# A change to a kernel

A Trainium2 kernel in raw Bass. Each change is traced through the code before it is run; then its result is given, and at the end why.

## The inputs

From the reference program:

~~~python
kernel_name = 'mk_sandwich_d1_jaxref_r8_e0248d'
_drawn_inputs = setup_inputs
def setup_inputs(seed: int=0):
    np.random.seed(seed)
    _w = jnp.asarray
    def _L0_attn_setup():
        import jax, jax.numpy as jnp
        import numpy as np
        B, T, C = (4, 512, 128)
        key = jax.random.key(seed)
        ks = jax.random.split(key, 6)
        s = 1.0 / np.sqrt(C)
        x = jax.random.normal(ks[0], (B, T, C), dtype=jnp.float32)
        Wi = jax.random.uniform(ks[1], (C, C), jnp.float32, -s, s)
        bi = jax.random.uniform(ks[2], (C,), jnp.float32, -s, s)
        Wr = jax.random.uniform(ks[3], (C, C), jnp.float32, -s, s)
        br = jax.random.uniform(ks[4], (C,), jnp.float32, -s, s)
        cap_lambda = jax.random.uniform(ks[5], (1,), jnp.float32, 0.9, 0.999)
        return {'x': x, 'Wi': Wi, 'bi': bi, 'Wr': Wr, 'br': br, 'cap_lambda': cap_lambda}
    _L0_attn_in = _L0_attn_setup()
    def _L0_ffn_setup():
        import jax, jax.numpy as jnp
        import numpy as np
        E = 32
        K = 4
        H = 128
        I = 96
        ROUTED_SCALING_FACTOR = 1.0
        key = jax.random.key(seed)
        k0, k1, k2, k3, k4, k5 = jax.random.split(key, 6)
        return {'hidden_states': jax.random.normal(k0, (1, 256, H), jnp.float32), 'gate_w': jax.random.normal(k1, (E, H), jnp.float32) * 0.02, 'w1': jax.random.normal(k2, (E, H, I), jnp.float32) * 0.02, 'w3': jax.random.normal(k3, (E, H, I), jnp.float32) * 0.02, 'w2': jax.random.normal(k4, (E, I, H), jnp.float32) * 0.02, 'e_bias': jax.random.normal(k5, (E,), jnp.float32) * 0.02}
    _L0_ffn_in = _L0_ffn_setup()
    _d = {'L0_attn_x': _L0_attn_in['x'], 'L0_attn_Wi': _L0_attn_in['Wi'], 'L0_attn_bi': _L0_attn_in['bi'], 'L0_attn_Wr': _L0_attn_in['Wr'], 'L0_attn_br': _L0_attn_in['br'], 'L0_attn_cap_lambda': _L0_attn_in['cap_lambda'], 'L0_ffn_gate_w': _L0_ffn_in['gate_w'], 'L0_ffn_w1': _L0_ffn_in['w1'], 'L0_ffn_w3': _L0_ffn_in['w3'], 'L0_ffn_w2': _L0_ffn_in['w2'], 'L0_ffn_e_bias': _L0_ffn_in['e_bias']}
    _x0 = _d['L0_attn_x']
    _d['L0_attn_x'] = jax.random.normal(jax.random.fold_in(jax.random.key(seed), 1), (16, 256, 128), dtype=_x0.dtype)
    del _x0
    return _d
def setup_inputs(seed=0):
    import zlib
    import numpy as np
    out = dict(_drawn_inputs(seed))
    spreads = {}
    factors = {'L0_attn_br': 4.451}
    for name, (base, spread) in spreads.items():
        noise = np.random.default_rng([zlib.crc32(name.encode()), seed]).standard_normal(out[name].shape)
        drawn = base * np.exp(spread * noise) if base else spread * noise
        out[name] = jnp.asarray(drawn.astype(out[name].dtype))
    for name, factor in factors.items():
        out[name] = (out[name] * factor).astype(out[name].dtype)
    return out
~~~

## The kernel

This version passes the check below. Parts that the changes do not touch are left out, as marked.

~~~python
from contextlib import ExitStack
import concourse.bass as bass
from concourse import mybir
ALU = mybir.AluOpType
ACT = mybir.ActivationFunctionType
AX_X = mybir.AxisListType.X
F32 = mybir.dt.float32
BF16 = mybir.dt.bfloat16
F16 = mybir.dt.float16
U32 = mybir.dt.uint32
I32 = mybir.dt.int32
P = 128
EPS = 1e-5
K = 4
GT = 4
# ... lines 16 to 22 stand in the diff
    TILES = B * T // P
    G = TILES // GT
    GH = G // HALVES
# ... lines 26 to 33 left out
    with ExitStack() as ctx:
        def sb(name, shape, dt=F32):
            return ctx.enter_context(nc.sbuf_tensor(name, shape, dt))
        def sem(name):
            return ctx.enter_context(nc.semaphore(name))
        bank = [ctx.enter_context(nc.psum_tensor(f"bank{i}", [P, 512], F32)) for i in range(8)]
        ps_xnT, ps_zi, ps_zr, ps_h, ps_x2T, ps_logit, ps_pos = bank[:7]
        ps_setup = bank[7]
        ps_xbT, ps_gu, ps_aT, ps_y = (bank[2 * i:2 * i + 2] for i in range(4))
        wi_raw, wr_raw, gate_raw = sb("wi_raw", [P, C]), sb("wr_raw", [P, C]), sb("gate_raw", [E, C])
        wiT, wrT, gateT = sb("wiT", [C, P]), sb("wrT", [C, P]), sb("gateT", [C, E])
        w13_h, w13_l = sb("w13_h", [C, E, 2, I], F16), sb("w13_l", [C, E, 2, I], F16)
        w2_h, w2_l = sb("w2_h", [I, E, C], F16), sb("w2_l", [I, E, C], F16)
        wmax, wtop = sb("wmax", [P, 2]), sb("wtop", [1, 2])
# ... lines 48 to 50 left out
        bias_i, bias_r, decay = sb("bias_i", [P, 1]), sb("bias_r", [P, 1]), sb("decay", [P, 6])
        ebias = sb("ebias", [P, E])
        ident = sb("ident", [P, P])
# ... lines 54 to 60 stand in the diff
        row_xs, row_ys = sb("row_xs", [P, TILES * K], U32), sb("row_ys", [P, TILES * K], U32)
# ... lines 62 to 67 stand in the diff
        sth, mvh, stdh = sb("sth", [P, GT, 6]), sb("mvh", [P, GT, 2]), sb("stdh", [P, GT])
# ... lines 69 to 79 stand in the diff
        cum, past, past_n = sb("cum", [P, E]), sb("past", [P, E]), sb("past_n", [P, E])
        ones_e = sb("ones_e", [P, E])
        tcol = sb("tcol", [P, 8])
# ... lines 83 to 90 left out
        act_h, act_l = sb("act_h", [P, 2, 2, I], F16), sb("act_l", [P, 2, 2, I], F16)
        aT, yb = sb("aT", [I, 2, 2, 2, P], F16), sb("yb", [P, 2, 2, C])
        yk = [sb(f"yk{h}", [P, TH, K, C]) for h in range(HALVES)]
# ... lines 94 to 110 stand in the diff
        s_fill = [sem(f"s_fill{h}") for h in range(HALVES)]
        s_tail = [sem(f"s_tail{h}") for h in range(HALVES)]
        s_xb = [[sem(f"s_xb{h}_{u}") for u in range(SLOTS)] for h in range(HALVES)]
        s_ys = [[sem(f"s_ys{h}_{p}") for p in range(2)] for h in range(HALVES)]
        b_xT, b_xh, b_xl, b_gu, b_tanh, b_silu, b_act, b_ah, b_al, b_aT, b_aTc, b_y, b_yc = (
            [sem(f"{n}{h}") for h in range(HALVES)] for n in (
                "b_xT", "b_xh", "b_xl", "b_gu", "b_tanh", "b_silu", "b_act", "b_ah", "b_al", "b_aT", "b_aTc", "b_y", "b_yc"))
# ... lines 118 to 124 stand in the diff
                eng.wait_ge(s, n)
        def wait_apart(eng, s, n):
            if not isinstance(n, int):
                eng.to_reg(n)
            eng.wait_ge(s_const, 2)
            eng.wait_ge(s, n)
# ... lines 131 to 143 left out
        def _(sp):
# ... lines 145 to 168 left out
            def blocks(h, most_before):
# ... lines 170 to 180 left out
                def step(q, stored):
                    rows = four(row_of[h], q * SLOTS + SLOTS, top)
                    for p in range(2):
                        sp.wait_ge(b_xT[h], q * 2 + p + 1)
                        for u in (2 * p, 2 * p + 1):
                            load(rows[u], u)
                        if stored is not None:
                            store(stored, p)
                rows = four(row_of[h], 0, top)
# ... lines 190 to 206 left out
            for h in range(HALVES):
                for g in range(h * GH, h * GH + GH):
                    sp.wait_ge(c_fin, g + 1)
                    sp.dma_start(out_rows[:, g * GT:(g + 1) * GT, :], x_sb[:, g * GT:(g + 1) * GT, :]).then_inc(s_out, 16)
            sp.wait_ge(s_out, 16 * G)
        @block.gpsimd
        def _(pool):
            pool.memset(zeros[:], 0.0).then_inc(s_const, 1)
            pool.memset(ident[:], 0.0).then_inc(s_z0, 1)
# ... lines 216 to 222 stand in the diff
            pool.memset(wmax[:], 0.0)
            pool.iota(iota_e[:], pattern=[[1, E]], base=0, channel_multiplier=0, allow_small_or_imprecise_dtypes=True)
            pool.iota(region_e[:], pattern=[[REGION, E]], base=0, channel_multiplier=0, allow_small_or_imprecise_dtypes=True)
# ... lines 226 to 229 left out
            pool.affine_select(out=before[:], in_=before[:], compare_op=ALU.is_ge, fill=0.0, base=-1,
                               pattern=[[1, P]], channel_multiplier=-1).then_inc(s_const, 1)
            for h in range(HALVES):
                for g in range(h * GH, h * GH + GH):
                    pool.wait_ge(v_row, g + 1)
# ... lines 235 to 242 left out
            for h in range(HALVES):
# ... lines 244 to 247 left out
                pool.wait_ge(v_pack, (h + 1) * GH)
                for g in range(h * GH, h * GH + GH):
                    for j in range(GT):
                        for k in range(K):
                            pool.indirect_dma_start(
# ... lines 253 to 273 stand in the diff
            act.wait_ge(l_act, 2)
            act.activation(decay[:, 3:4], decay[:, 2:3], ACT.Ln, bias=1.0).then_inc(s_decay, 1)
            act.mul(bias_i[:], bias_i[:], 0.5)
            act.mul(bias_r[:], bias_r[:], 0.5).then_inc(s_bias, 1)
# ... lines 278 to 301 stand in the diff
                act.activation(stdh[:], mvh[:, :, 1], ACT.Sqrt, bias=eps_c[:]).then_inc(a_stdh, 1)
# ... lines 303 to 317 stand in the diff
                    std_first(s + 1)
                if mix:
# ... lines 320 to 336 stand in the diff
            step(G + 1, False, False, False, True)
            for h in range(HALVES):
                most = steps_value(act, h)
# ... lines 340 to 343 left out
                def slot(t, p, on):
# ... lines 345 to 357 left out
                    if on[1]:
                        act.wait_ge(b_gu[h], t)
                        act.activation(act_t[:, o, :, :], ps_gu[o][:, 0:4 * I].rearrange(
                            "t (b w i) -> t b w i", b=2, w=2)[:, :, 0, :], ACT.Tanh, scale=wscale[:, 2:3]).then_inc(b_tanh[h], 1)
                for t in range(6):
                    slot(t, t % 2, stages(t))
                with act.Fori(1, most + 1) as q:
                    for p in range(2):
# ... lines 366 to 484 stand in the diff
                    n[0] += 1
                    ins.then_inc(l_tab, 1)
                    dve.wait_ge(l_tab, n[0])
                dve.wait_ge(pe_cnt, h + 1)
                link(dve.tensor_copy(cnt[:], ps_pos[:, 128:128 + E]))
                if h + 1 < HALVES:
                    dve.wait_ge(v_seen, (h + 1) * GH)
                    dve.memset(seen[:], 0.0).then_inc(v_seen, 1)
# ... lines 493 to 512 left out
                dve.tensor_copy(row_of[h][:], ps_setup[0:1, P:2 * P]).then_inc(v_tab, 1)
                link(dve.tensor_tensor(past[:], cum[:], nblk[:], ALU.subtract))
                link(dve.scalar_tensor_tensor(out=pack[:], in0=past[:], scalar=float(P), in1=region_e[:],
                                              op0=ALU.mult, op1=ALU.subtract))
                for g in range(h * GH, (h + 1) * GH):
                    link(dve.tensor_tensor(picked[:], hot_all[:, g * GT:(g + 1) * GT, :, :],
                                           pack[:].unsqueeze(1).unsqueeze(1).to_broadcast([P, GT, K, E]), ALU.mult))
                    link(dve.tensor_reduce(wsel[:], picked[:], AX_X, ALU.add))
# ... lines 521 to 541 stand in the diff
                dve.tensor_reduce(wmax[0:I, 1:2], w2_raw.rearrange("i e c -> i (e c)"), AX_X, ALU.max,
                                  apply_absolute_value=True).then_inc(v_wmax, 1)
            def weights_scale():
                n = [0]
                def link(ins):
                    n[0] += 1
                    ins.then_inc(v_wrow, 1)
                    dve.wait_ge(v_wrow, n[0])
                dve.wait_ge(pe_wmax, 1)
# ... lines 551 to 559 left out
                dve.tensor_copy(wscale[:, 0:4], ps_setup[:, 0:4]).then_inc(v_wscale, 1)
            def weights_rest():
                dve.wait_ge(v_wscale, 1)
                for part, (lo, hi, raw) in enumerate(((w13_l[:], w13_h[:], w13_raw), (w2_l[:], w2_h[:], w2_raw))):
                    dve.wait_ge(a_wh, part + 1)
                    rows = raw.shape[0]
# ... lines 566 to 587 stand in the diff
                if h:
                    for p in range(2):
                        wait_apart(dve, s_ys[0][p], most_before * 16 + 48)
                most_before = most
                def slot(t, q, p, on):
                    gu = ps_gu[p][:, 0:4 * I].rearrange("t (b w i) -> t b w i", b=2, w=2)
                    if on[2]:
                        dve.wait_ge(b_tanh[h], t - 1)
                        dve.scalar_tensor_tensor(out=silu2[:, p, :, :], in0=act_t[:, p, :, :], scalar=1.0,
                                                 in1=gu[:, :, 0, :], op0=ALU.add, op1=ALU.mult).then_inc(b_silu[h], 1)
# ... lines 598 to 615 left out
                with dve.Fori(1, most + 1) as q:
                    for p in range(2):
                        slot(q * 2 + 4 + p, q, p, stages())
                for t in range(4):
# ... lines 620 to 630 stand in the diff
                for k in range(K):
                    for j in range(GT):
                        t = g * GT + j
                        y = yk[h][:, t - h * TH, k, :]
                        if k == 0:
                            ins = dve.tensor_scalar(mix[:, b, j, :], y, wt_all[:, t, 0:1], None, ALU.mult)
                        else:
# ... lines 638 to 650 stand in the diff
                dve.wait_ge(s_fin, GT * (g + 1))
                dve.tensor_tensor(x_sb[:, g * GT:(g + 1) * GT, :], mix[:, b, :, :], x_sb[:, g * GT:(g + 1) * GT, :],
                                  ALU.add).then_inc(c_fin, 1)
            dve.tensor_scalar(wt_all[:], wt_all[:], wscale[:, 3:4], None, ALU.mult).then_inc(v_wt, 1)
            dve.wait_ge(v_wt, G + 1)
# ... lines 656 to 661 left out
        def _(pe):
            pe.wait_ge(s_const, 2)
            pe.wait_ge(s_wmix, 48)
            pe.transpose(ps_setup[:, 0:P], wi_raw[:], ident[:])
            pe.transpose(ps_setup[:, P:2 * P], wr_raw[:], ident[:])
# ... lines 667 to 673 stand in the diff
                ins.then_inc(pe_xnT, 1)
                pe.wait_ge(a_xnT, g + 1)
                pe.matmul(ps_zi[:], wiT[:], xnT[:], start=True, stop=True)
                pe.matmul(ps_zr[:], wrT[:], xnT[:], start=True, stop=True).then_inc(pe_z, 1)
            def mixed(g):
                pe.wait_ge(v_scan, g + 1)
                for j in range(GT):
# ... lines 681 to 687 stand in the diff
                ins.then_inc(pe_x2T, 1)
                pe.wait_ge(a_x2T, g + 1)
                for j in range(GT):
                    ins = pe.matmul(ps_logit[:, j * E:(j + 1) * E], xn2T[:, j * P:(j + 1) * P], gateT[:],
                                    start=True, stop=True)
                ins.then_inc(pe_logit, 1)
            def positions(g, reset):
                pe.wait_ge(v_mask, g + 1)
                ge(pe, v_seen, g + reset)
                for j in range(GT):
                    dst = ps_pos[:, j * E:(j + 1) * E]
                    pe.matmul(dst, ones[:], seen[:], start=True, stop=False)
                    for i in range(j):
                        pe.matmul(dst, ones[:], mask[:, i, :], start=False, stop=False)
                    ins = pe.matmul(dst, before[:], mask[:, j, :], start=False, stop=True)
                ins.then_inc(pe_pos, 1)
            def tables(h):
                pe.wait_ge(v_seen, (h + 1) * GH + h)
                pe.matmul(ps_pos[:, 128:128 + E], ones[:], seen[:], start=True, stop=True).then_inc(pe_cnt, 1)
# ... lines 707 to 736 stand in the diff
            for h in range(HALVES):
                most = steps_value(pe, h)
                if h:
# ... lines 740 to 779 left out
                def step(t, q, on0, on1):
                    e_y = back_experts(expert_of[h], q * SLOTS, E - 1) if on1[4] else [None] * 4
                    at = 0 if isinstance(q, int) and q == -2 else q * SLOTS + 6
                    e_gu = gu_experts(expert_of[h], at, E - 1)
                    if isinstance(q, int) and q == -2:
                        e_gu = [None] * 2 + e_gu[0:2]
                    slot(t, q, 0, on0, e_gu[0:2], e_y[0:2])
                    slot(t + 1, q, 1, on1, e_gu[2:4], e_y[2:4])
# ... lines 788 to 812 left out
    for kind, rows in (("xs", (experts + 1) * (tokens + P)), ("ys", blocks * P)):
# ... lines 814 to 817 left out
~~~

## The check

Each version is built for the chip and then run in the instruction-level simulator with its race detector on. The run must end, and the outputs must be finite and agree with the reference within bounds. A version can fail by a data race, a semaphore race, a deadlock, NaN or inf, wrong values, a read of memory that it has not written, or a refusal by the build. The simulator fills memory that was never written with NaN and refuses most reads of bytes that still belong to an earlier tile. The race detector takes semaphore waits and drains, with what follows from them, as order. Queue order serves between TensorE's matmuls and transposes, except in the row-tile case below; on another engine it does not order a compute instruction's write after an earlier compute instruction's read, whatever the distance. It also counts as data races, when nothing orders them, two engines on one PSUM bank and 32-partition quadrant, reads included; two matmuls from different row tiles of one tiling mode into one bank and quadrant; and two Pool instructions in which different Q7 cores both read or both write the same 16 partitions, the cores being counted from each operand's start partition. A wait on an engine's compute instruction covers its earlier compute instructions. Most reads of SBUF or PSUM bytes last written under another tensor's name are refused, padding included.

## Change 1, to the kernel above

~~~diff
--- before.py
+++ after.py
@@ -16,7 +16,6 @@
 HALVES = 2
 SLOTS = 4
 DVE_TABLES = 26
-DVE_ROUTE = 15
 def sandwich_kernel(nc: bass.Bass, x, Wi, bi, Wr, br, cap, gate_w, w1, w3, w2, e_bias, out, xs, ys):
     B, T, C = x.shape
     E, _, I = w1.shape
@@ -54,7 +53,7 @@
         before = sb("before", [P, P], BF16)
         ones = sb("ones", [P, P], BF16)
         iota_e, region_e, iota_p = sb("iota_e", [P, E]), sb("region_e", [P, E]), sb("iota_p", [P, 1])
-        eps_c, neg_half = sb("eps_c", [P, 1]), sb("neg_half", [P, GT])
+        eps_c = sb("eps_c", [P, 1])
         zeros = sb("zeros", [P, P])
         x_sb = sb("x_sb", [P, TILES, C])
         xn2_all = sb("xn2_all", [P, TILES, C])
@@ -62,6 +61,7 @@
         row_f = sb("row_f", [P, TILES, K])
         wt_all = sb("wt_all", [P, TILES, K])
         st1, mv1, std1 = sb("st1", [P, GT, 6]), sb("mv1", [P, GT, 2]), sb("std1", [P, GT])
+        shift1, shifth, shift2 = (sb(n, [P, GT]) for n in ("shift1", "shifth", "shift2"))
         rstd1, xn, xnT = sb("rstd1", [P, GT]), sb("xn", [P, GT, C]), sb("xnT", [C, GC])
         ti, tr, at, at2, bq = (sb(n, [P, GC]) for n in ("ti", "tr", "at", "at2", "bq"))
         gated, gx, hT = sb("gated", [P, GC]), sb("gx", [P, GC]), sb("hT", [P, GC])
@@ -69,11 +69,12 @@
         rstdh, hn = sb("rstdh", [P, GT]), sb("hn", [P, GT, C])
         st2, mv2, std2 = sb("st2", [P, GT, 6]), sb("mv2", [P, GT, 2]), sb("std2", [P, GT])
         rstd2, xn2, xn2T = sb("rstd2", [P, GT]), sb("xn2", [P, GT, C]), sb("xn2T", [C, GC])
-        th, score, biased = sb("th", [P, GT, E]), sb("score", [P, GT, E]), sb("biased", [P, GT, E])
+        th, ebias_half, biased = sb("th", [P, GT, E]), sb("ebias_half", [P, E]), sb("biased", [P, GT, E])
         top, top_i, top_f = sb("top", [P, GT, 8]), sb("top_i", [P, GT, 8], U32), sb("top_f", [P, GT, K])
         hot_all, picked = sb("hot_all", [P, TILES, K, E], BF16), sb("picked", [P, GT, K, E])
         mask, seen, add4 = sb("mask", [P, GT, E], BF16), sb("seen", [P, E], BF16), sb("add4", [P, E])
         pos = sb("pos", [P, GT, E])
+        chosen, wscore = sb("chosen", [P, GT, K, E]), sb("wscore", [P, GT, K])
         wsel, wsum, winv = sb("wsel", [P, GT, K]), sb("wsum", [P, GT]), sb("winv", [P, GT])
         cnt, cnt_up, nblk_i, nblk = sb("cnt", [P, E]), sb("cnt_up", [P, E], I32), sb("nblk_i", [P, E], I32), sb("nblk", [P, E])
         pack = sb("pack", [P, E])
@@ -94,17 +95,24 @@
         w13_raw = yk[1][:].rearrange("p t k c -> p (t k c)")[:, 0:E * 2 * I].rearrange("p (e w i) -> p e w i", e=E, w=2)
         w2_raw = yk[0][:].rearrange("p t k c -> p (t k c)")[0:I, 0:E * C].rearrange("p (e c) -> p e c", e=E)
         mix = sb("mix", [P, 2, GT, C])
-        st3, mv3, ve3, rstd3 = sb("st3", [P, GT, 6]), sb("mv3", [P, 2, GT, 2]), sb("ve3", [P, 2, GT]), sb("rstd3", [P, 2, GT])
+        st3, mv3, std3, rstd3 = sb("st3", [P, GT, 6]), sb("mv3", [P, 2, GT, 2]), sb("std3", [P, 2, GT]), sb("rstd3", [P, 2, GT])
         s_wmix, s_wexp, s_small, s_x = sem("s_wmix"), sem("s_wexp"), sem("s_small"), sem("s_x")
+        v_ebias = sem("v_ebias")
         s_const, s_z0, s_setT, s_wT, s_bias, s_decay = (sem(n) for n in (
             "s_const", "s_z0", "s_setT", "s_wT", "s_bias", "s_decay"))
-        v_var1, a_std1, v_xn, pe_xnT, a_xnT, pe_z, a_at, a_gate, v_gated, v_scan, pe_h = (sem(n) for n in (
-            "v_var1", "a_std1", "v_xn", "pe_xnT", "a_xnT", "pe_z", "a_at", "a_gate", "v_gated", "v_scan", "pe_h"))
-        v_varh, a_stdh, v_x1, v_var2, a_std2 = (sem(n) for n in ("v_varh", "a_stdh", "v_x1", "v_var2", "a_std2"))
-        v_xn2, pe_x2T, a_x2T, a_x2c, pe_logit, a_th, v_mask, pe_pos, v_row, v_wt, v_seen = (sem(n) for n in (
-            "v_xn2", "pe_x2T", "a_x2T", "a_x2c", "pe_logit", "a_th", "v_mask", "pe_pos", "v_row", "v_wt", "v_seen"))
-        l_ln1, l_scan, l_x1, l_route, l_act, l_tab, l_mix = (sem(n) for n in (
-            "l_ln1", "l_scan", "l_x1", "l_route", "l_act", "l_tab", "l_mix"))
+        v_var1, a_std1, v_rstd1, v_shift1, a_xn, pe_xnT, a_xnT, pe_z, a_t, a_at, a_at2, a_gate = (sem(n) for n in (
+            "v_var1", "a_std1", "v_rstd1", "v_shift1", "a_xn", "pe_xnT", "a_xnT", "pe_z", "a_t", "a_at", "a_at2", "a_gate"))
+        v_gated, v_gx, v_scan, pe_h = (sem(n) for n in ("v_gated", "v_gx", "v_scan", "pe_h"))
+        v_sth, v_varh, a_stdh, v_rstdh, v_shifth, a_hn, v_x1, v_st2, v_var2, a_std2, v_st1 = (sem(n) for n in (
+            "v_sth", "v_varh", "a_stdh", "v_rstdh", "v_shifth", "a_hn", "v_x1", "v_st2", "v_var2", "a_std2", "v_st1"))
+        v_rstd2, v_shift2, a_xn2, pe_x2T, a_x2T, a_x2c, pe_logit, a_th = (sem(n) for n in (
+            "v_rstd2", "v_shift2", "a_xn2", "pe_x2T", "a_x2T", "a_x2c", "pe_logit", "a_th"))
+        v_biased, v_top, v_top_i, v_top_f, v_hot, v_mask, v_add4, v_seen = (sem(n) for n in (
+            "v_biased", "v_top", "v_top_i", "v_top_f", "v_hot", "v_mask", "v_add4", "v_seen"))
+        v_chosen, v_wsel, v_wscore, v_wsum, v_winv, v_wt = (sem(n) for n in (
+            "v_chosen", "v_wsel", "v_wscore", "v_wsum", "v_winv", "v_wt"))
+        pe_pos, v_pos, v_picked, v_rowf, v_row = (sem(n) for n in ("pe_pos", "v_pos", "v_picked", "v_rowf", "v_row"))
+        l_act, l_tab, l_mix = (sem(n) for n in ("l_act", "l_tab", "l_mix"))
         s_scat = [sem(f"s_scat{h}") for h in range(HALVES)]
         v_pack = sem("v_pack")
         pe_cnt, v_tcol, pe_tab, v_tab = sem("pe_cnt"), sem("v_tcol"), sem("pe_tab"), sem("v_tab")
@@ -118,7 +126,7 @@
         v_wmax, pe_wmax, v_wrow, pe_wrow, v_wscale, a_wh, v_wl = (sem(n) for n in (
             "v_wmax", "pe_wmax", "v_wrow", "pe_wrow", "v_wscale", "a_wh", "v_wl"))
         s_yk = [sem("s_yk0"), sem("s_yk1")]
-        c_ve, c_pow, s_fin, c_fin = sem("c_ve"), sem("c_pow"), sem("s_fin"), sem("c_fin")
+        c_ve, c_std, c_rstd, s_fin, c_fin = (sem(n) for n in ("c_ve", "c_std", "c_rstd", "s_fin", "c_fin"))
         s_out = sem("s_out")
         def ge(eng, s, n):
             if not isinstance(n, int) or n > 0:
@@ -216,7 +224,6 @@
             pool.memset(before[:], 1.0).then_inc(s_z0, 1)
             pool.memset(ones[:], 1.0)
             pool.memset(eps_c[:], EPS)
-            pool.memset(neg_half[:], -0.5)
             pool.memset(ones_e[:], 1.0)
             pool.memset(seen[:], 0.0)
             pool.memset(ones_row[:], 1.0)
@@ -253,21 +260,13 @@
                                 out=yk[h][:, g * GT + j - h * TH, k, :], out_offset=None, in_=ys[h],
                                 in_offset=bass.IndirectOffsetOnAxis(ap=row_ys[:, (g * GT + j) * K + k:(g * GT + j) * K + k + 1], axis=0),
                             ).then_inc(s_yk[g % 2], 16)
-                    if g == G - 1:
-                        for p in (g - 1, g):
-                            pool.wait_ge(c_ve, p + 1)
-                            pool.tensor_tensor(out=rstd3[:, p % 2, :], in0=ve3[:, p % 2, :], in1=neg_half[:],
-                                               op=ALU.pow).then_inc(c_pow, 1)
-                    elif g:
-                        pool.wait_ge(c_ve, g)
-                        pool.tensor_tensor(out=rstd3[:, (g - 1) % 2, :], in0=ve3[:, (g - 1) % 2, :], in1=neg_half[:],
-                                           op=ALU.pow).then_inc(c_pow, 1)
         @block.scalar
         def _(act):
+            act.wait_ge(s_small, 64)
+            act.wait_ge(s_wmix, 48)
             act.dma_start(w13_raw[:, :, 0, :], w1.rearrange("e h i -> h e i")).then_inc(s_wexp, 16)
             act.dma_start(w13_raw[:, :, 1, :], w3.rearrange("e h i -> h e i")).then_inc(s_wexp, 16)
             act.dma_start(w2_raw, w2.rearrange("e i h -> i e h")).then_inc(s_wexp, 16)
-            act.wait_ge(s_small, 64)
             act.activation(decay[:, 1:2], decay[:, 0:1], ACT.Abs).then_inc(l_act, 1)
             act.wait_ge(l_act, 1)
             act.activation(decay[:, 2:3], decay[:, 1:2], ACT.Exp, scale=-1.0).then_inc(l_act, 1)
@@ -278,24 +277,32 @@
             act.wait_ge(s_bias, 1)
             act.wait_ge(s_decay, 2)
             act.wait_ge(s_const, 2)
+            def norm(out, source, rstd, shift):
+                for j in range(GT):
+                    ins = act.activation(out[:, j, :], source(j), ACT.Identity, bias=shift[:, j:j + 1], scale=rstd[:, j:j + 1])
+                return ins
             def mixer(g):
+                act.wait_ge(v_shift1, g + 1)
+                ge(act, pe_xnT, g)
+                norm(xn, lambda j: x_sb[:, bass.ds(g * GT + j, 1), :].rearrange("p a c -> p (a c)"),
+                     rstd1, shift1).then_inc(a_xn, 1)
                 act.wait_ge(pe_xnT, g + 1)
                 ge(act, v_gated, g)
                 ge(act, pe_z, g)
                 act.copy(xnT[:], ps_xnT[:]).then_inc(a_xnT, 1)
                 act.wait_ge(pe_z, g + 1)
                 act.activation(ti[:], ps_zi[:], ACT.Tanh, bias=bias_i[:], scale=0.5)
-                act.activation(tr[:], ps_zr[:], ACT.Tanh, bias=bias_r[:], scale=0.5).then_inc(l_act, 1)
-                act.wait_ge(l_act, g * 2 + 3)
+                act.activation(tr[:], ps_zr[:], ACT.Tanh, bias=bias_r[:], scale=0.5).then_inc(a_t, 1)
+                act.wait_ge(a_t, g + 1)
                 ge(act, v_scan, g)
                 act.activation(at[:], tr[:], ACT.Exp, bias=decay[:, 5:6], scale=decay[:, 5:6]).then_inc(a_at, 1)
                 act.wait_ge(a_at, g + 1)
-                act.activation(at2[:], at[:], ACT.Square).then_inc(l_act, 1)
+                act.activation(at2[:], at[:], ACT.Square).then_inc(a_at2, 1)
             def std_first(g):
                 act.wait_ge(v_var1, g + 1)
                 act.activation(std1[:], mv1[:, :, 1], ACT.Sqrt, bias=eps_c[:]).then_inc(a_std1, 1)
             def root(g):
-                act.wait_ge(l_act, g * 2 + 4)
+                act.wait_ge(a_at2, g + 1)
                 act.activation(bq[:], at2[:], ACT.Sqrt, bias=decay[:, 4:5], scale=-0.25).then_inc(a_gate, 1)
             def std_mixed(g):
                 act.wait_ge(v_varh, g + 1)
@@ -303,15 +310,26 @@
             def std_second(g):
                 act.wait_ge(v_var2, g + 1)
                 act.activation(std2[:], mv2[:, :, 1], ACT.Sqrt, bias=eps_c[:]).then_inc(a_std2, 1)
+            def norm_mixed(g):
+                act.wait_ge(v_shifth, g + 1)
+                norm(hn, lambda j: ps_h[:, j * P:(j + 1) * P], rstdh, shifth).then_inc(a_hn, 1)
+            def norm_second(g):
+                act.wait_ge(v_shift2, g + 1)
+                ge(act, pe_x2T, g)
+                ge(act, a_x2c, g)
+                norm(xn2, lambda j: x_sb[:, bass.ds(g * GT + j, 1), :].rearrange("p a c -> p (a c)"),
+                     rstd2, shift2).then_inc(a_xn2, 1)
             def router(g):
                 act.wait_ge(pe_x2T, g + 1)
                 ge(act, pe_logit, g)
                 act.copy(xn2T[:], ps_x2T[:]).then_inc(a_x2T, 1)
+                act.wait_ge(a_xn2, g + 1)
                 act.copy(xn2_all[:, bass.ds(g * GT, GT), :], xn2[:]).then_inc(a_x2c, 1)
                 act.wait_ge(pe_logit, g + 1)
+                ge(act, v_chosen, g)
                 act.activation(th[:].rearrange("p j e -> p (j e)"), ps_logit[:, 0:GT * E], ACT.Tanh,
                                scale=0.5).then_inc(a_th, 1)
-            def step(s, mix, nxt, old, route):
+            def step(s, mix, nxt, old, sec):
                 if mix:
                     mixer(s)
                 if nxt:
@@ -320,17 +338,20 @@
                     root(s)
                 if old:
                     std_mixed(s - 1)
-                if route:
+                if sec:
                     std_second(s - 2)
+                    norm_second(s - 2)
+                if old:
+                    norm_mixed(s - 1)
+                if sec:
                     router(s - 2)
             std_first(0)
-            step(0, True, True, False, False)
-            step(1, True, True, True, False)
-            step(2, True, True, True, True)
+            for s in range(4):
+                step(s, True, True, s >= 1, s >= 2)
             act.wait_ge(v_wscale, 1)
             act.activation(w13_h[:], w13_raw, ACT.Identity, scale=wscale[:, 0:1]).then_inc(a_wh, 1)
             act.activation(w2_h[:], w2_raw, ACT.Identity, scale=wscale[0:I, 1:2]).then_inc(a_wh, 1)
-            with act.Fori(3, G - 1) as s:
+            with act.Fori(4, G - 1) as s:
                 step(s, True, True, True, True)
             step(G - 1, True, False, True, True)
             step(G, False, False, True, True)
@@ -366,119 +387,161 @@
                         slot(q * 2 + 4 + p, p, stages())
                 for t in range(4):
                     slot(most * 2 + 6 + t, t % 2, stages(left=t))
+            for g in range(G):
+                act.wait_ge(c_ve, g + 1)
+                act.activation(std3[:, g % 2, :], mv3[:, g % 2, :, 1], ACT.Sqrt, bias=eps_c[:]).then_inc(c_std, 1)
         @block.vector
         def _(dve):
-            dve.wait_ge(s_small, 64)
-            dve.memset(decay[:, 4:5], 0.25)
-            dve.wait_ge(s_decay, 1)
-            dve.scalar_tensor_tensor(out=decay[:, 5:6], in0=decay[:, 0:1], scalar=0.0, in1=decay[:, 3:4],
-                                     op0=ALU.max, op1=ALU.add).then_inc(l_tab, 1)
-            dve.wait_ge(l_tab, 1)
-            dve.tensor_scalar(decay[:, 5:6], decay[:, 5:6], -4.0, None, ALU.mult).then_inc(s_decay, 1)
-            dve.wait_ge(s_setT, 1)
-            dve.tensor_copy(wiT[:], ps_setup[:, 0:P])
-            dve.tensor_copy(wrT[:], ps_setup[:, P:2 * P])
-            dve.tensor_copy(gateT[:], ps_setup[:, 2 * P:2 * P + E]).then_inc(s_wT, 1)
-            dve.wait_ge(s_const, 2)
-            def stats(source, st, mv, link, n):
+            def bn(source, st):
                 for j in range(GT):
                     ins = dve.bn_stats(st[:, j, :], source(j))
-                ins.then_inc(link, 1)
-                wait_apart(dve, link, n)
+                return ins
+            def aggregate(st, mv):
                 for j in range(GT):
                     ins = dve.bn_aggr(mv[:, j, :], st[:, j, :])
                 return ins
+            def x_tile(g):
+                return lambda j: x_sb[:, bass.ds(g * GT + j, 1), :].rearrange("p a c -> p (a c)")
             def stats_first(g):
                 wait_apart(dve, s_x, 16 * (g + 1))
-                stats(lambda j: x_sb[:, bass.ds(g * GT + j, 1), :].rearrange("p a c -> p (a c)"),
-                      st1, mv1, l_ln1, g * 2 + 1).then_inc(v_var1, 1)
-            def norm_first(g):
-                dve.wait_ge(a_std1, g + 1)
-                dve.reciprocal(rstd1[:], std1[:]).then_inc(l_ln1, 1)
-                dve.wait_ge(l_ln1, g * 2 + 2)
-                ge(dve, pe_xnT, g)
-                for j in range(GT):
-                    ins = dve.tensor_scalar(xn[:, j, :], x_sb[:, bass.ds(g * GT + j, 1), :].rearrange("p a c -> p (a c)"),
-                                            mv1[:, j, 0:1], rstd1[:, j:j + 1], ALU.subtract, ALU.mult)
-                ins.then_inc(v_xn, 1)
+                bn(x_tile(g), st1).then_inc(v_st1, 1)
+            def var_first(g):
+                wait_apart(dve, v_st1, g + 1)
+                ge(dve, v_shift1, g)
+                aggregate(st1, mv1).then_inc(v_var1, 1)
+            def rstd(g, a_std, r, std, v_rstd):
+                dve.wait_ge(a_std, g + 1)
+                dve.reciprocal(r[:], std[:]).then_inc(v_rstd, 1)
+            def shift(g, v_rstd, r, mv, out, v_shift):
+                dve.wait_ge(v_rstd, g + 1)
+                dve.scalar_tensor_tensor(out=out[:], in0=mv[:, :, 0], scalar=-1.0, in1=r[:],
+                                         op0=ALU.mult, op1=ALU.mult).then_inc(v_shift, 1)
             def recur(g):
                 dve.wait_ge(a_gate, g + 1)
                 dve.scalar_tensor_tensor(out=gated[:], in0=ti[:], scalar=1.0, in1=xnT[:],
                                          op0=ALU.add, op1=ALU.mult).then_inc(v_gated, 1)
                 dve.wait_ge(v_gated, g + 1)
-                dve.tensor_tensor(gx[:], bq[:], gated[:], ALU.mult).then_inc(l_scan, 1)
-                dve.wait_ge(l_scan, g + 1)
+                dve.tensor_tensor(gx[:], bq[:], gated[:], ALU.mult).then_inc(v_gx, 1)
+            def scan(g):
+                dve.wait_ge(v_gx, g + 1)
                 ge(dve, pe_h, g)
                 for t in range(0, GC, SEQ):
                     ins = dve.tensor_tensor_scan(hT[:, t:t + SEQ], at[:, t:t + SEQ], gx[:, t:t + SEQ], 0.0,
                                                  ALU.mult, ALU.add)
                 ins.then_inc(v_scan, 1)
-            def stats_mixed(g):
-                wait_apart(dve, pe_h, g + 1)
-                stats(lambda j: ps_h[:, j * P:(j + 1) * P], sth, mvh, l_x1, g * 4 + 1).then_inc(v_varh, 1)
             def add_mixed(g):
-                dve.wait_ge(a_stdh, g + 1)
-                dve.reciprocal(rstdh[:], stdh[:]).then_inc(l_x1, 1)
-                dve.wait_ge(l_x1, g * 4 + 2)
-                for j in range(GT):
-                    ins = dve.tensor_scalar(hn[:, j, :], ps_h[:, j * P:(j + 1) * P],
-                                            mvh[:, j, 0:1], rstdh[:, j:j + 1], ALU.subtract, ALU.mult)
-                ins.then_inc(l_x1, 1)
-                dve.wait_ge(l_x1, g * 4 + 3)
+                dve.wait_ge(a_hn, g + 1)
                 dve.tensor_tensor(x_sb[:, bass.ds(g * GT, GT), :], x_sb[:, bass.ds(g * GT, GT), :], hn[:],
                                   ALU.add).then_inc(v_x1, 1)
-                wait_apart(dve, v_x1, g + 1)
-                stats(lambda j: x_sb[:, bass.ds(g * GT + j, 1), :].rearrange("p a c -> p (a c)"),
-                      st2, mv2, l_x1, g * 4 + 4).then_inc(v_var2, 1)
-            def norm_second(g):
-                dve.wait_ge(a_std2, g + 1)
-                dve.reciprocal(rstd2[:], std2[:]).then_inc(l_route, 1)
-                dve.wait_ge(l_route, g * DVE_ROUTE + 1)
-                ge(dve, pe_x2T, g)
-                ge(dve, a_x2c, g)
-                for j in range(GT):
-                    ins = dve.tensor_scalar(xn2[:, j, :], x_sb[:, bass.ds(g * GT + j, 1), :].rearrange("p a c -> p (a c)"),
-                                            mv2[:, j, 0:1], rstd2[:, j:j + 1], ALU.subtract, ALU.mult)
-                ins.then_inc(v_xn2, 1)
-            def route(g):
-                n = [1]
-                def link(ins):
-                    n[0] += 1
-                    ins.then_inc(l_route, 1)
-                    wait_apart(dve, l_route, g * DVE_ROUTE + n[0])
+            def choose(g):
                 dve.wait_ge(a_th, g + 1)
-                link(dve.tensor_scalar(score[:], th[:], 0.5, 0.5, ALU.mult, ALU.add))
-                link(dve.tensor_tensor(biased[:], score[:], ebias[:].unsqueeze(1).to_broadcast([P, GT, E]), ALU.add))
+                dve.scalar_tensor_tensor(out=biased[:], in0=th[:], scalar=0.5,
+                                         in1=ebias_half[:].unsqueeze(1).to_broadcast([P, GT, E]),
+                                         op0=ALU.mult, op1=ALU.add).then_inc(v_biased, 1)
+            def best(g):
+                wait_apart(dve, v_biased, g + 1)
                 for j in range(GT):
                     ins = dve.max(top[:, j, :], biased[:, j, :])
-                link(ins)
+                ins.then_inc(v_top, 1)
+            def best_experts(g):
+                wait_apart(dve, v_top, g + 1)
                 for j in range(GT):
                     ins = dve.max_index(top_i[:, j, :], top[:, j, :], biased[:, j, :])
-                link(ins)
-                link(dve.tensor_copy(top_f[:], top_i[:, :, 0:K]))
-                hot = hot_all[:, bass.ds(g * GT, GT), :, :]
-                link(dve.tensor_tensor(hot, iota_e[:].unsqueeze(1).unsqueeze(1).to_broadcast([P, GT, K, E]),
-                                       top_f[:].unsqueeze(3).to_broadcast([P, GT, K, E]), ALU.is_equal))
+                ins.then_inc(v_top_i, 1)
+            def one_hot(g):
+                dve.wait_ge(v_top_f, g + 1)
+                dve.tensor_tensor(hot_all[:, bass.ds(g * GT, GT), :, :],
+                                  iota_e[:].unsqueeze(1).unsqueeze(1).to_broadcast([P, GT, K, E]),
+                                  top_f[:].unsqueeze(3).to_broadcast([P, GT, K, E]), ALU.is_equal).then_inc(v_hot, 1)
+            def masks(g):
+                wait_apart(dve, v_hot, g + 1)
+                ge(dve, pe_pos, g)
                 with nc.allow_low_precision(reason="a mask of zeros and ones"):
-                    dve.tensor_reduce(mask[:], hot.rearrange("p j k e -> p j e k"), AX_X, ALU.add).then_inc(v_mask, 1)
-                link(dve.tensor_tensor(picked[:], hot, score[:].unsqueeze(2).to_broadcast([P, GT, K, E]), ALU.mult))
-                link(dve.tensor_reduce(wsel[:], picked[:], AX_X, ALU.add))
-                link(dve.tensor_reduce(wsum[:], wsel[:], AX_X, ALU.add))
-                link(dve.reciprocal(winv[:], wsum[:]))
-                dve.tensor_tensor(wt_all[:, bass.ds(g * GT, GT), :], wsel[:],
-                                  winv[:].unsqueeze(2).to_broadcast([P, GT, K]), ALU.mult).then_inc(v_wt, 1)
+                    dve.tensor_reduce(mask[:], hot_all[:, bass.ds(g * GT, GT), :, :].rearrange("p j k e -> p j e k"),
+                                      AX_X, ALU.add).then_inc(v_mask, 1)
+            def weights_chosen(g):
+                dve.tensor_tensor(chosen[:], hot_all[:, bass.ds(g * GT, GT), :, :],
+                                  th[:].unsqueeze(2).to_broadcast([P, GT, K, E]), ALU.mult).then_inc(v_chosen, 1)
+            def count(g, reset=0):
+                dve.wait_ge(v_mask, g + 1)
+                dve.tensor_reduce(add4[:], mask[:].rearrange("p j e -> p e j"), AX_X, ALU.add).then_inc(v_add4, 1)
+                dve.wait_ge(v_chosen, g + 1)
+                dve.tensor_reduce(wsel[:], chosen[:], AX_X, ALU.add).then_inc(v_wsel, 1)
                 dve.wait_ge(pe_pos, g + 1)
-                link(dve.tensor_tensor(pos[:], ps_pos[:, 0:GT * E].rearrange("p (j e) -> p j e", j=GT),
-                                       region_e[:].unsqueeze(1).to_broadcast([P, GT, E]), ALU.add))
-                link(dve.tensor_tensor(picked[:], hot, pos[:].unsqueeze(2).to_broadcast([P, GT, K, E]), ALU.mult))
-                rows = row_f[:, bass.ds(g * GT, GT), :]
-                link(dve.tensor_reduce(rows, picked[:], AX_X, ALU.add))
-                dve.tensor_copy(row_xs[:, bass.ds(g * GT * K, GT * K)].rearrange("p (j k) -> p j k", j=GT),
-                                rows).then_inc(v_row, 1)
-                link(dve.tensor_reduce(add4[:], mask[:].rearrange("p j e -> p e j"), AX_X, ALU.add))
+                dve.tensor_tensor(pos[:], ps_pos[:, 0:GT * E].rearrange("p (j e) -> p j e", j=GT),
+                                  region_e[:].unsqueeze(1).to_broadcast([P, GT, E]), ALU.add).then_inc(v_pos, 1)
+                dve.wait_ge(v_add4, g + 1)
                 with nc.allow_low_precision(reason="counts of at most 16"):
                     dve.tensor_tensor(seen[:], seen[:], add4[:], ALU.add).then_inc(v_seen, 1)
-                assert n[0] == DVE_ROUTE
+            def rows(g):
+                dve.wait_ge(v_pos, g + 1)
+                dve.tensor_tensor(picked[:], hot_all[:, bass.ds(g * GT, GT), :, :],
+                                  pos[:].unsqueeze(2).to_broadcast([P, GT, K, E]), ALU.mult).then_inc(v_picked, 1)
+                dve.wait_ge(v_wsel, g + 1)
+                dve.tensor_scalar(wscore[:], wsel[:], 0.5, 0.5, ALU.mult, ALU.add).then_inc(v_wscore, 1)
+                wait_apart(dve, v_picked, g + 1)
+                group = row_f[:, bass.ds(g * GT, GT), :]
+                dve.tensor_reduce(group, picked[:], AX_X, ALU.add).then_inc(v_rowf, 1)
+                dve.wait_ge(v_wscore, g + 1)
+                dve.tensor_reduce(wsum[:], wscore[:], AX_X, ALU.add).then_inc(v_wsum, 1)
+                dve.wait_ge(v_rowf, g + 1)
+                dve.tensor_copy(row_xs[:, bass.ds(g * GT * K, GT * K)].rearrange("p (j k) -> p j k", j=GT),
+                                group).then_inc(v_row, 1)
+                dve.wait_ge(v_wsum, g + 1)
+                dve.reciprocal(winv[:], wsum[:]).then_inc(v_winv, 1)
+            def step(s, mix, nxt, old, sec, rt):
+                if mix:
+                    rstd(s, a_std1, rstd1, std1, v_rstd1)
+                if rt:
+                    choose(s - 3)
+                if mix:
+                    shift(s, v_rstd1, rstd1, mv1, shift1, v_shift1)
+                if old:
+                    wait_apart(dve, pe_h, s)
+                    bn(lambda j: ps_h[:, j * P:(j + 1) * P], sth).then_inc(v_sth, 1)
+                if rt:
+                    best(s - 3)
+                if old:
+                    wait_apart(dve, v_sth, s)
+                    aggregate(sth, mvh).then_inc(v_varh, 1)
+                if rt:
+                    best_experts(s - 3)
+                if nxt:
+                    stats_first(s + 1)
+                if rt:
+                    dve.wait_ge(v_top_i, s - 2)
+                    dve.tensor_copy(top_f[:], top_i[:, :, 0:K]).then_inc(v_top_f, 1)
+                if nxt:
+                    var_first(s + 1)
+                if rt:
+                    one_hot(s - 3)
+                    masks(s - 3)
+                    weights_chosen(s - 3)
+                    count(s - 3)
+                    rows(s - 3)
+                if sec:
+                    rstd(s - 2, a_std2, rstd2, std2, v_rstd2)
+                if rt:
+                    dve.wait_ge(v_winv, s - 2)
+                    dve.tensor_tensor(wt_all[:, bass.ds((s - 3) * GT, GT), :], wscore[:],
+                                      winv[:].unsqueeze(2).to_broadcast([P, GT, K]), ALU.mult).then_inc(v_wt, 1)
+                if old:
+                    rstd(s - 1, a_stdh, rstdh, stdh, v_rstdh)
+                if sec:
+                    shift(s - 2, v_rstd2, rstd2, mv2, shift2, v_shift2)
+                if old:
+                    shift(s - 1, v_rstdh, rstdh, mvh, shifth, v_shifth)
+                if mix:
+                    recur(s)
+                if old:
+                    add_mixed(s - 1)
+                if mix:
+                    scan(s)
+                if old:
+                    wait_apart(dve, v_x1, s)
+                    bn(x_tile(s - 1), st2).then_inc(v_st2, 1)
+                    wait_apart(dve, v_st2, s)
+                    aggregate(st2, mv2).then_inc(v_var2, 1)
             def tables(h):
                 n = [h * DVE_TABLES + 1]
                 def link(ins):
@@ -521,21 +584,6 @@
                     dve.tensor_tensor(row_ys[:, g * GT * K:(g + 1) * GT * K].rearrange("p (j k) -> p j k", j=GT),
                                       row_f[:, g * GT:(g + 1) * GT, :], wsel[:], ALU.add).then_inc(v_pack, 1)
                 assert n[0] == (h + 1) * DVE_TABLES + 1
-            def step(s, mix, nxt, old, rt):
-                if mix:
-                    norm_first(s)
-                if old:
-                    stats_mixed(s - 1)
-                if nxt:
-                    stats_first(s + 1)
-                if rt:
-                    norm_second(s - 2)
-                if old:
-                    add_mixed(s - 1)
-                if mix:
-                    recur(s)
-                if rt:
-                    route(s - 2)
             def weights_max():
                 dve.wait_ge(s_wexp, 48)
                 dve.tensor_reduce(wmax[:, 0:1], w13_raw.rearrange("c e w i -> c (e w i)"), AX_X, ALU.max, apply_absolute_value=True)
@@ -566,22 +614,34 @@
                     ins = dve.scalar_tensor_tensor(out=lo, in0=raw, scalar=wscale[0:rows, part:part + 1], in1=hi,
                                                    op0=ALU.mult, op1=ALU.subtract)
                 ins.then_inc(v_wl, 1)
+            stats_first(0)
+            var_first(0)
+            dve.wait_ge(s_small, 64)
+            dve.memset(decay[:, 4:5], 0.25)
+            dve.wait_ge(s_decay, 1)
+            dve.scalar_tensor_tensor(out=decay[:, 5:6], in0=decay[:, 0:1], scalar=0.0, in1=decay[:, 3:4],
+                                     op0=ALU.max, op1=ALU.add).then_inc(l_tab, 1)
+            dve.wait_ge(l_tab, 1)
+            dve.tensor_scalar(decay[:, 5:6], decay[:, 5:6], -4.0, None, ALU.mult).then_inc(s_decay, 1)
+            dve.wait_ge(s_setT, 1)
+            dve.tensor_copy(wiT[:], ps_setup[:, 0:P])
+            dve.tensor_copy(wrT[:], ps_setup[:, P:2 * P])
+            dve.tensor_copy(gateT[:], ps_setup[:, 2 * P:2 * P + E]).then_inc(s_wT, 1)
+            dve.wait_ge(s_const, 2)
             dve.tensor_copy(ident_h[:], ident[:]).then_inc(s_wT, 1)
-            stats_first(0)
-            step(0, True, True, False, False)
-            step(1, True, True, True, False)
-            weights_max()
-            step(2, True, True, True, True)
+            dve.tensor_scalar(ebias_half[:], ebias[:], 0.5, None, ALU.add).then_inc(v_ebias, 1)
+            dve.wait_ge(v_ebias, 1)
+            for s in range(4):
+                step(s, True, True, s >= 1, s >= 2, s >= 3)
+                if s == 2:
+                    weights_max()
             weights_scale()
+            with dve.Fori(4, GH + 3) as s:
+                step(s, True, True, True, True, True)
             weights_rest()
-            with dve.Fori(3, GH + 2) as s:
-                step(s, True, True, True, True)
             tables(0)
-            with dve.Fori(GH + 2, G - 1) as s:
-                step(s, True, True, True, True)
-            step(G - 1, True, False, True, True)
-            step(G, False, False, True, True)
-            step(G + 1, False, False, False, True)
+            for s in range(GH + 3, G + 3):
+                step(s, s < G, s + 1 < G, s <= G, s <= G + 1, True)
             tables(1)
             for h in range(HALVES):
                 most = steps_value(dve, h)
@@ -620,11 +680,11 @@
                     slot(most * 2 + 6 + t, most + 1 + t // 2, t % 2, stages(left=t))
             def combine(g, h):
                 b = g % 2
-                n = [g * 6]
+                n = [g * (K + 1)]
                 def link(ins):
                     n[0] += 1
                     ins.then_inc(l_mix, 1)
-                    dve.wait_ge(l_mix, n[0])
+                    wait_apart(dve, l_mix, n[0])
                 if g >= 2:
                     dve.wait_ge(c_fin, g - 1)
                 dve.wait_ge(s_yk[b], 16 * GT * K * (g // 2 + 1))
@@ -638,13 +698,14 @@
                             ins = dve.scalar_tensor_tensor(out=mix[:, b, j, :], in0=y, scalar=wt_all[:, t, k:k + 1],
                                                            in1=mix[:, b, j, :], op0=ALU.mult, op1=ALU.add)
                     link(ins)
-                stats(lambda j: mix[:, b, j, :], st3, mv3[:, b, :, :], l_mix, n[0] + 1).then_inc(l_mix, 1)
-                n[0] += 2
-                dve.wait_ge(l_mix, n[0])
-                dve.tensor_scalar(ve3[:, b, :], mv3[:, b, :, 1], EPS, None, ALU.add).then_inc(c_ve, 1)
+                link(bn(lambda j: mix[:, b, j, :], st3))
+                aggregate(st3, mv3[:, b, :, :]).then_inc(c_ve, 1)
+                assert n[0] == (g + 1) * (K + 1)
             def finish(g):
                 b = g % 2
-                dve.wait_ge(c_pow, g + 1)
+                dve.wait_ge(c_std, g + 1)
+                dve.reciprocal(rstd3[:, b, :], std3[:, b, :]).then_inc(c_rstd, 1)
+                dve.wait_ge(c_rstd, g + 1)
                 for j in range(GT):
                     dve.tensor_scalar(mix[:, b, j, :], mix[:, b, j, :], mv3[:, b, j, 0:1], rstd3[:, b, j:j + 1],
                                       ALU.subtract, ALU.mult).then_inc(s_fin, 1)
@@ -667,7 +728,7 @@
             pe.transpose(ps_setup[:, 2 * P:2 * P + E], gate_raw[:], ident[0:E, 0:E]).then_inc(s_setT, 1)
             pe.wait_ge(s_wT, 2)
             def mixer(g):
-                pe.wait_ge(v_xn, g + 1)
+                pe.wait_ge(a_xn, g + 1)
                 ge(pe, a_xnT, g)
                 for j in range(GT):
                     ins = pe.transpose(ps_xnT[:, j * P:(j + 1) * P], xn[:, j, :], ident[:])
@@ -681,7 +742,7 @@
                     ins = pe.transpose(ps_h[:, j * P:(j + 1) * P], hT[:, j * P:(j + 1) * P], ident[:])
                 ins.then_inc(pe_h, 1)
             def router(g):
-                pe.wait_ge(v_xn2, g + 1)
+                pe.wait_ge(a_xn2, g + 1)
                 ge(pe, a_x2T, g)
                 for j in range(GT):
                     ins = pe.transpose(ps_x2T[:, j * P:(j + 1) * P], xn2[:, j, :], ident[:])
@@ -707,30 +768,28 @@
                 pe.wait_ge(v_tcol, h + 1)
                 pe.transpose(ps_setup[0:1, 0:P], tcol[:, 2:3], ident[:])
                 pe.transpose(ps_setup[0:1, P:2 * P], tcol[:, 5:6], ident[:]).then_inc(pe_tab, 1)
-            def step(s, mix, rt, reset=0):
+            def step(s, mix, sec, rt, reset=0):
                 if mix:
                     mixer(s)
                 if rt:
+                    positions(s - 3, reset)
+                if sec:
                     router(s - 2)
                 if mix:
                     mixed(s)
-                if rt:
-                    positions(s - 2, reset)
-            step(0, True, False)
-            step(1, True, False)
-            pe.wait_ge(v_wmax, 1)
-            pe.transpose(ps_setup[0:1, 0:P], wmax[:, 0:1], ident[:])
-            pe.transpose(ps_setup[0:1, P:2 * P], wmax[:, 1:2], ident[:]).then_inc(pe_wmax, 1)
-            step(2, True, True)
+            for s in range(4):
+                step(s, True, s >= 2, s >= 3)
+                if s == 2:
+                    pe.wait_ge(v_wmax, 1)
+                    pe.transpose(ps_setup[0:1, 0:P], wmax[:, 0:1], ident[:])
+                    pe.transpose(ps_setup[0:1, P:2 * P], wmax[:, 1:2], ident[:]).then_inc(pe_wmax, 1)
             pe.wait_ge(v_wrow, 8)
             pe.matmul(ps_setup[:, 0:4], ones_row[:], wrow[:, 0:4], start=True, stop=True).then_inc(pe_wrow, 1)
-            with pe.Fori(3, GH + 2) as s:
-                step(s, True, True)
+            with pe.Fori(4, GH + 3) as s:
+                step(s, True, True, True)
             tables(0)
-            with pe.Fori(GH + 2, G) as s:
-                step(s, True, True, 1)
-            step(G, False, True, 1)
-            step(G + 1, False, True, 1)
+            for s in range(GH + 3, G + 3):
+                step(s, s < G, s < G + 2, True, 1)
             tables(1)
             pe.wait_ge(v_wl, 1)
             back_experts, gu_experts = rows_loader(pe, "expert_y", 4), rows_loader(pe, "expert_gu", 4)
~~~

### Trace

1. Hunks in order.
 - Constants: `DVE_ROUTE` goes.
 - Buffers: `neg_half`, `score`, `ve3` go; `shift1/h/2`, `ebias_half`, `chosen`, `wscore`, `std3` come (about 3 KiB per partition, `chosen` 2 KiB of it).
 - Semaphores: the `l_ln1/l_scan/l_x1/l_route` counters become one semaphore per link; `c_pow` becomes `c_std`, `c_rstd`.
 - Pool: the `neg_half` memset goes, and so does the `c_ve` wait plus `pow` block in the gather loop on `s_yk`.
 - ScalarE: expert weight DMAs after `s_small`, `s_wmix`; normalisations as Identity with scale and bias; `std3` loop at the end.
 - VectorE: step rewritten, routing one step later (`s - 3`); `combine` counts `K + 1` links.
 - PE: `positions(s - 3)` before `router(s - 2)`; loop limits moved.

2. Trip counts. G = 8, GH = 4. ScalarE: s = 0..3, Fori 4..6, then 7, 8, 9, so `router` covers 0..7. VectorE: 0..3, 4..6, 7..10, so `count` covers 0..7. PE: the same, `sec` for s < 10. `tables(0)` comes after s = 6, when `count(3)` is done: `v_seen` = 4, as `tables(0)` on PE asks. The memset makes it 5, and `positions(4, 1)` asks 4 + 1. `tables(1)` asks 9 and gets it. These counts close.

3. Does the new step order deadlock? Middle trip, s = 5. VectorE `choose(2)` needs `a_th` 3, from ScalarE step 4. `count(2)` needs `pe_pos` 3; PE reaches it after `mixer(5)`, which needs `a_xn` 6, fed by `v_shift1` 6, incremented earlier in this VectorE step. `rstd2` needs `a_std2` 4; ScalarE gets there after `v_var1` 7 and `v_varh` 5, both already given. `add_mixed(4)` needs `a_hn` 5, after `v_shift2` 4 and `v_shifth` 5, also given. ScalarE `router(3)` needs `v_chosen` 3, given. At the start, `v_wscale` is met after VectorE step 3, whose PE partner has `pe_wmax` after step 2. No cycle.

4. First normalisation. `mv1` is rewritten behind `ge(dve, v_shift1, g)`, so after `shift(g-1)`, and `a_std1` covers ScalarE's read. `rstd1` and `shift1` are rewritten after `a_std1` s+1, incremented by a ScalarE instruction later than `norm` of the previous group. `xn` is guarded by `ge(act, pe_xnT, g)`. RAW: `v_shift1` covers `rstd1` and `shift1`.

5. Mixed normalisation. Can PE overwrite `ps_h` while ScalarE reads it? `mixed(g)` waits for `v_scan` g+1, and `scan(g)` follows `add_mixed(g-1)`, which waited for `a_hn` g. That closes both the data and the bank question. VectorE's bn read precedes `v_varh`, hence precedes ScalarE's read. `hn` is rewritten after `v_shifth`, behind the earlier add.

6. Second normalisation. `xn2` is guarded by `pe_x2T` and `a_x2c`; its copy waits for `a_xn2` g+1. `mv2` is rewritten after `v_x1` s, later than `shift2(s-2)`. Closed.

7. Recurrence. `at2` is rewritten after `v_scan` g, which follows the `a_gate` g wait, covering `root(g-1)`. `gx` and `gated` are covered by the same chain. `scan` waits for `v_gx` g+1 despite the add in between.

8. Routing. `biased` = 0.5·th + (0.5 + ebias), the same sum regrouped. The selected th values give `wscore` = 0.5·wsel + 0.5, the same scores. `th` is rewritten behind `ge(act, v_chosen, g)`, later than `choose` and `max_index`. `mask` is rewritten after `v_hot` g+1 (covers `add4`) and `pe_pos` g. `seen` is updated after `pe_pos` g+1 and `v_add4` g+1. `picked`, `wsel`, `winv` each sit behind a wait on a later instruction than their last reader. `ebias_half` has `v_ebias`; its source load is in left-out lines, presumably under `s_small`.

9. Combine. Links per group: K + 1 = 5, matching `n = [g * (K + 1)]`. `std3[:, b]` is rewritten after `c_ve` g+1, and `combine(g)` waited for `c_fin` g-1, so the older reciprocal is done. `mv3` closes likewise. The ScalarE loop follows both halves' slots, and `wt_all` scaling shows the combine work follows them on VectorE also.

10. The removed Pool block. What waits went with it? Before: at the end of group g (0 < g < 7), `pool.wait_ge(c_ve, g)`. Group 2 was thus issued only after `c_ve` 1, that is after `combine(0)` had passed `dve.wait_ge(s_yk[b], 16 * GT * K * (g // 2 + 1))` = 256 on `s_yk[0]`. Group 3 was issued after `c_ve` 2, behind `combine(1)`'s wait on `s_yk[1]`. The same held up to group 7.

11. After: within half 0, Pool waits for `v_pack` ≥ 4 and issues groups 0, 1, 2, 3, 16 gathers each, with nothing between groups. Groups 0 and 2 both do `.then_inc(s_yk[g % 2], 16)` on `s_yk[0]`: 32 DMAs, 512 increments, none ordered against the VectorE wait for 256.

12. Could queue order save it? The Trainium skill's page "DMA: Bandwidth & Descriptors" says that DMAs through one queue are not ordered in completion, that each engine posts its own +1, and that two DMAs in flight on one semaphore let a threshold pass before the earlier one has landed. So 256 can consist of, say, 250 increments from group 0 and 6 from group 2. `combine(0)` would then read `yk[0]` rows that may not have landed.

13. Could another wait order group 2's increments? `combine(0)` waits for `s_yk[0]` alone; `c_fin` applies only from g = 2, and it reaches Pool nowhere in the printed gather loop. Left-out lines before the loop stand ahead of all four groups of a half and cannot separate group 0 from group 2. The late arrival of VectorE at `combine` is timing only. `s_yk[1]` with groups 1 and 3 has the same fault, and half 1 repeats it with 4/6 and 5/7.

14. Weighing. The rewritten pipeline closes on counts, reuse and deadlock. The removed `c_ve` waits were the only printed order keeping one group per parity semaphore in flight. The first consequence is at `combine(0)`: a wait for 256 on `s_yk[0]` that increments of group 0 or group 2 can meet, on every schedule as far as ordering goes. The unproved read of `yk[0]` comes second, as a data race from the same cause. The forecast is a semaphore race on `s_yk`.

Verdict before the run: it fails with a semaphore race (chance of passing: 10 in 100).

### Result

The version failed with a semaphore race.

~~~text
SemaphoreRace: DVE (I-3386) waits for semaphore $224 s_yk0 >= 256, which can be met by Pool (I-1159) (incremented it to 16), Pool (I-1162) (incremented it to 32), Pool (I-1165) (incremented it to 48), Pool (I-1168) (incremented it to 64), Pool (I-1171) (incremented it to 80), Pool (I-1174) (incremented it to 96), Pool (I-1177) (incremented it to 112), Pool (I-1180) (incremented it to 128), Pool (I-1183) (incremented it to 144), Pool (I-1186) (incremented it to 160), Pool (I-1189) (incremented it to 176), Pool (I-1192) (incremented it to 192), Pool (I-1195) (incremented it to 208), Pool (I-1198) (incremented it to 224), Pool (I-1201) (incremented it to 240), Pool (I-1204) (incremented it to 256) and also by Pool (I-1255) (incremented it to 272), Pool (I-1258) (incremented it to 288), Pool (I-1261) (incremented it to 304), Pool (I-1264) (incremented it to 320), Pool (I-1267) (incremented i
~~~

## Trying a fix

Steps 10 to 13 found it. The cut message has DVE's `s_yk0 >= 256` met by sixteen gathers ending at 256, group 0, or by those from 272, group 2. Group g needs `c_ve` g - 1 on Pool before its first gather, restoring order without `pow`.

~~~diff
--- before.py
+++ after.py
@@ -255,4 +255,5 @@
                 pool.wait_ge(v_pack, (h + 1) * GH)
                 for g in range(h * GH, h * GH + GH):
+                    ge(pool, c_ve, g - 1)
                     for j in range(GT):
                         for k in range(K):
~~~

`c_ve` g - 1 comes from `combine(g - 2)`, after its wait on the same `s_yk`, so each new batch is ordered behind that wait, across the halves too. `combine(g - 2)` needs only earlier groups, and `c_std` comes from ScalarE without Pool, so no cycle appears. No count or space changes. The remaining risk is a second fault in the rewritten pipeline, which the printed waits do not suggest, or in the left-out lines. Chance of passing: 87 in 100.

The patched version passed the check.

The run confirms that `ge(pool, c_ve, g - 1)` removes the race and that Pool and `combine` do not deadlock in the simulator; the patched version was not run on a chip. It cures the fault. It gives up having all four groups of a half in flight together, since group g now waits for all of `combine(g - 2)`. The forecast's claim of no cycle also rests on the left-out order of the `combine` calls.

## Why change 1 failed

The deciding rule is settled: an increment that a wait did not count, but that could meet the wait in place of a counted one, is safe only when it is ordered after the wait or after the increments that the wait counted. Before the change, `pool.wait_ge(c_ve, g)` at the end of groups 1 to 6 supplied the first kind of order.

A chip is exposed too (not run): the Trainium skill's page "DMA: Bandwidth & Descriptors" says that engines finish independently, and that two DMAs in flight on one semaphore let a wait pass before the earlier data has landed, seen as stale partitions on trn2.

The trace in hindsight. The forecast before the first run was right. Steps 10 and 11 decided it and hold.

Step 1 is false in "about 3 KiB per partition": `chosen` 2048, `ebias_half` 128, `wscore` 64, the three shifts 48 and `std3` 32 make 2320 bytes.

Step 8 guessed the `ebias` load, "presumably under `s_small`". Step 13 touched left-out lines before the loop. The pass of the patched version also supports the no-deadlock finding of step 3 and the reuse findings of steps 4 to 9, in the simulator.

To carry over. When a change removes a step from a queue whose later instructions increment a semaphore, list the waits that leave with it. Check whether one of them ordered those increments after another engine's wait that does not count them, or after the increments that this wait counts.
